# A change to a kernel

A Trainium2 kernel in raw Bass. Each change is traced through the code before it is run; then its result is given, and at the end why.

## The inputs

From the reference program:

~~~python
kernel_name = 'mk_adaln_d2_jaxref_r8_750dd2'
~~~

The reference program's inputs, by name, type and shape:

~~~text
L0_attn_x: float32 [16, 256, 128]
L0_attn_A: float32 [16]
L0_attn_W_b: float32 [16, 128]
L0_attn_b_b: float32 [16]
L0_attn_W_c: float32 [128, 16]
L0_attn_b_c: float32 [128]
L0_attn_D: float32 [128]
L0_attn_W_t: float32 [1, 128]
L0_attn_b_t: float32 [1]
L0_attn_W_o: float32 [128, 128]
L0_attn_b_o: float32 [128]
L0_ffn_gate_weight: float32 [8, 128]
L0_ffn_gate_up_proj: float32 [8, 256, 128]
L0_ffn_down_proj: float32 [8, 128, 128]
L0_ffn_similarity_matrix: float32 [8, 8]
L0_c: float32 [16, 128]
L0_wmod: float32 [128, 768]
L1_attn_w_q: float32 [128, 128]
L1_attn_w_k: float32 [128, 128]
L1_attn_w_v: float32 [128, 128]
L1_attn_w_o: float32 [128, 128]
L1_attn_rel_emb: float32 [65, 8]
L1_ffn_Wr1: float32 [128, 32]
L1_ffn_br1: float32 [32]
L1_ffn_Wr2: float32 [32, 8]
L1_ffn_br2: float32 [8]
L1_ffn_Ws1: float32 [128, 512]
L1_ffn_bs1: float32 [512]
L1_ffn_Ws2: float32 [512, 128]
L1_ffn_bs2: float32 [128]
L1_ffn_We1: float32 [8, 128, 512]
L1_ffn_be1: float32 [8, 512]
L1_ffn_We2: float32 [8, 512, 128]
L1_ffn_be2: float32 [8, 128]
L1_c: float32 [16, 128]
L1_wmod: float32 [128, 768]
~~~

## The kernel

This version passes the check below. Parts that the changes do not touch are left out, as marked.

~~~python
from contextlib import ExitStack
import concourse.bass as bass
from concourse import mybir
F32 = mybir.dt.float32
BF16 = mybir.dt.bfloat16
U32 = mybir.dt.uint32
ALU = mybir.AluOpType
ACT = mybir.ActivationFunctionType
AX = mybir.AxisListType.X
P = 128
B, S, D = 16, 256, 128
TOK = B * S
NT = TOK // P
CH = 512
NC = TOK // CH
TPC = CH // P
# ... lines 17 to 20 left out
NEG = -1e18
E = 8
F0 = 128
# ... lines 24 to 30 stand in the diff
PH = HS // 4
BLK = S // REL
BX = 2 * REL - 1
BQ = 2 * REL
BG = 8
PQ = S + P
PX = PQ + REL
RING = 5
HALF = 12
VW = HD + 1
# ... lines 41 to 43 left out
GT = 256
UT = 4
NG = (2 * TOK + E * (GT - 1)) // GT
FULL = (NG - 1) // UT
# ... lines 48 to 53 stand in the diff
        def sb(name, shape, dt=F32):
            return ctx.enter_context(nc.sbuf_tensor("sb_" + name, shape, dt))
        def sem(name):
            return ctx.enter_context(nc.semaphore(name))
        bank = [ctx.enter_context(nc.psum_tensor(f"bank{i}", [P, 512], F32)) for i in range(8)]
        def scratch(name, shape, dt=F32):
            return nc.dram_tensor(name, shape, dt).ap()
        X = sb("X", [P, NT, D])
        GATE = sb("GATE", [P, 2, B, D])
        ident = sb("ident", [P, P])
        identb = sb("identb", [P, P], BF16)
        ones = sb("ones", [P, P])
        cT = sb("cT", [P, 2, B])
        scT = sb("scT", [P, 2, B])
        MOD = sb("MOD", [P, 2, 6, B])
# ... lines 69 to 82 left out
            def take(self, n, dt=F32):
                words = n if dt == F32 else (n + 1) // 2
                v = arena[:, self.at:self.at + words]
                self.at += words
                assert self.at <= ARENA, self.at * 4
                return v if dt == F32 else v.bitcast(BF16)
        R = Region()
        hT = R.take(TOK)
        ACC = R.take(NT * D).rearrange("p (t d) -> p t d", t=NT)
        dense_base = R.at
        R = Region(dense_base)
# ... lines 94 to 111 left out
        R = Region(dense_base)
        gateT = R.take(E)
        sim = R.take(E * E).rearrange("p (i j) -> p i j", i=E)
        iota = R.take(E)
        NE = NT * E
        def table(n=NE):
            return R.take(n)
        LG, PR, EQ, OH1, OH2, CD, WT = [table().rearrange("p (t e) -> p t e", t=NT) for _ in range(7)]
        m1, m2, ssum, idx, w1, w2 = [table(NT) for _ in range(6)]
# ... lines 121 to 131 left out
        moe0_end = R.at
        R = Region(moe_base)
        Wr1 = R.take(32)
        Wr2 = R.take(E)
        br1 = R.take(1)
        RT1 = R.take(2 * CH).rearrange("p (s n) -> p s n", s=2)
# ... lines 138 to 149 stand in the diff
        moe_units = R.at
        HM1 = R.take(2 * KB1 * CH).rearrange("p (s k n) -> p s k n", s=2, k=KB1)
        R = Region(moe_units)
        HMT = R.take(2 * KB1 * GT).rearrange("p (s k n) -> p s k n", s=2, k=KB1)
        XR = R.take(UT * 2 * RW).rearrange("p (s r n) -> p s r n", s=UT, r=2)
# ... lines 155 to 158 left out
        R = Region(dense_base)
# ... lines 160 to 171 left out
        R = Region(0)
        BH, BL = [[R.take(P // 2 * BQ, BF16).rearrange("p (m q) -> p m q", q=BQ) for _ in range(2)] for _ in range(2)]
        PT = R.take(HS * PX).rearrange("p (h q) -> p h q", h=HS)
# ... lines 175 to 188 left out
        CTS = [TMP[:, 0, :], TMP[:, 1, :]] + [XN[:, k, :, :].rearrange("p t d -> p (t d)") for k in range(2)]
# ... lines 190 to 192 left out
        R = Region(0)
        C1 = R.take(TOK)
        R1 = R.take(TOK)
        R = Region(early)
# ... lines 197 to 202 left out
        gD = scratch("gates", [4, B, D])
        qD = scratch("q_parts", [H, 32, TOK], BF16)
        kD = scratch("k_parts", [H, 32, TOK], BF16)
# ... lines 206 to 213 stand in the diff
        s_set = sem("s_set")
        s_cm = sem("s_cm")
        s_mod = sem("s_mod")
# ... lines 217 to 225 left out
        s_m1 = sem("s_m1")
# ... lines 227 to 234 left out
        s_wm = [sem("s_wm0"), sem("s_wm1")]
        s_lg = sem("s_lg")
        s_el = sem("s_el")
# ... lines 238 to 293 left out
        s_relu = sem("s_relu")
        s_pad = sem("s_pad")
        s_back = sem("s_back")
        s_rows = sem("s_rows")
        s_ids = sem("s_ids")
        s_tot = sem("s_tot")
        s_rank = sem("s_rank")
        s_dest = sem("s_dest")
        s_disp = sem("s_disp")
# ... lines 303 to 314 left out
        s_yl = [sem(f"s_yl{c}") for c in range(NC)]
        s_turn = sem("s_turn")
        s_y1 = sem("s_y1")
# ... lines 318 to 323 stand in the diff
            if isinstance(v, int) and v <= 0:
                return
            eng.wait_ge(s, v)
        @block.sync
        def _(sp):
            n = [0]
            def const(dst, src):
                sp.dma_start(dst, src).then_inc(s_const, 16)
                n[0] += 1
            sp.dma_start(cT[:, :, :], A["cT"]).then_inc(s_cw, 16)
            sp.dma_start(wmod[:, :, :], A["wmod"]).then_inc(s_cw, 16)
            for c in range(NC):
                sp.dma_start(X[:, c * TPC:(c + 1) * TPC, :],
                             A["x"][c * CH:(c + 1) * CH, :].rearrange("(t p) d -> p t d", p=P)).then_inc(s_x[c], 16)
# ... lines 338 to 342 left out
            const(small[:, 0:1], A["bb8"])
            const(small[:, 1:2], A["A8"])
            const(small[:, 2:3], A["bt"])
            const(small[:, 3:4], A["Dv"])
            const(bcol[:, :], A["bc"])
# ... lines 348 to 356 stand in the diff
                sp.dma_start(dst, src).then_inc(s_tab, 16)
            sp.wait_ge(s_gg, 1)
            sp.dma_start(gD.rearrange("g b f -> b g f"), GG[:, :, :]).then_inc(s_gst, 16)
# ... lines 360 to 365 stand in the diff
            def w0_load(e, k):
                sp.dma_start(W0[:, k, :], A["w0"][e]).then_inc(s_w[0][k], 16)
            w0_load(0, 0)
# ... lines 369 to 374 left out
            sp.dma_start(GATE[:, :, :, :].rearrange("p g b f -> p (g b f)"),
                         gD[2:4].rearrange("g b f -> (g b f)").partition_broadcast(P)).then_inc(s_gld, 16)
            for dst, src in ((Wqkv[:, :, :], A["wqkv"]), (ropes[:, :, :], A["ropes"]), (rel0[:, :], A["rel0"]),
                             (relv[:, :], A["rel0r"])):
                sp.dma_start(dst, src).then_inc(s_wp, 16)
            def load_pair(i, k):
                at = i * CH
# ... lines 382 to 409 left out
            def store_values(i):
                for w in range(4):
                    s, hb = w % 2, w // 2
                    sp.wait_ge(s_pe, i * 4 + w + 1)
                    at = i * CH + s * S
                    for j in (3, 2, 1, 0):
                        src = CTS[w][32 * j:32 * j + VW, :].rearrange("v (g q) -> v g q", g=2)
# ... lines 417 to 419 left out
            def store_relative(i):
                sp.wait_ge(s_re, i * 4 + 4)
                for s in range(2):
                    for t in (1, 0):
                        for j in range(4):
                            for c in range(2):
                                at = i * CH + s * S + t * P + 32 * j + 16 * c
# ... lines 427 to 450 left out
            values = cD.rearrange("(h v) t -> h v t", v=VW)
            sp.dma_start(DN[0:H * (NP - 1), :], values[:, HD, 0:part].rearrange("h (c t) -> c h t", c=NP - 1)
                         ).then_inc(s_din, 16)
            sp.dma_start(selp[:, :, :], A["selp"]).then_inc(s_wo, 16)
            sp.dma_start(woT1[:, :], A["woT1"]).then_inc(s_wo, 16)
            for k, (lo, hi) in enumerate(((0, 2 * CH), (2 * CH, part))):
                sp.dma_start(C1[:, lo:hi], values[:, 0:HD, lo:hi]).then_inc(s_cin[k], 16)
# ... lines 458 to 461 left out
            sp.dma_start(DN7[0:H, :], values[:, HD, part:TOK]).then_inc(s_din7, 16)
            sp.dma_start(chunk(C1, NP - 1), values[:, 0:HD, part:TOK]).then_inc(s_cin[2], 16)
            store_relative(NP - 1)
            sp.wait_ge(s_rst, 16 * 32 * NP)
            sp.dma_start(chunk(R1, NP - 1), chunk(rD, NP - 1)).then_inc(s_cin[2], 16)
# ... lines 467 to 482 stand in the diff
                load_tile(k, k)
            def next_tiles(i, n):
# ... lines 485 to 492 left out
            for c in range(NC):
                for k in range(2):
                    at = k * TOK + c * CH
                    sp.dma_start(YG[k][:, c * TPC:(c + 1) * TPC, :],
                                 yD[at:at + CH, :].rearrange("(t p) d -> p t d", p=P)).then_inc(s_yl[c], 16)
# ... lines 498 to 503 left out
        def _(pool):
# ... lines 505 to 549 left out
            def join(c):
                pool.wait_ge(s_cin[0 if c < 2 else 1 if c < NC - 1 else 2], 32)
                nc.gpsimd.tensor_tensor(chunk(C1, c), chunk(C1, c), chunk(R1, c), ALU.add).then_inc(s_cr, 1)
# ... lines 553 to 558 left out
            join(NC - 1)
            for c in (NC - 2, NC - 1):
# ... lines 561 to 575 stand in the diff
                for r in range(2):
                    nc.gpsimd.indirect_dma_start(
                        yD[:, :], bass.IndirectOffsetOnAxis(ap=rid[:, k, r:r + 1], axis=0),
                        YS[:, k, r, :], None).then_inc(s_yo[k], 16)
            with pool.Fori(0, FULL) as i:
                for k in range(UT):
# ... lines 582 to 588 stand in the diff
                nc.gpsimd.tensor_tensor(YG[1][:, cs, :], YG[1][:, cs, :],
                                        w2[:, cs].unsqueeze(2).to_broadcast([P, TPC, D]), ALU.mult).then_inc(s_y2, 1)
        @block.scalar
        def _(act):
            act.wait_ge(s_cw, 32)
            nc.scalar.activation(scT[:, :, :], cT[:, :, :], ACT.Silu).then_inc(s_cm, 1)
            def layer_norm(n, then=None):
                l, first = n // 2, 3 * (n % 2)
                act.wait_ge(s_mv, (n + 1) * NC)
                nc.scalar.activation(SD[:, :], MV[:, :, 1], ACT.Sqrt, bias=epsc[:, :]).then_inc(s_sd, 1)
                for c in range(NC):
                    act.wait_ge(s_tr, n * NC + c + 1)
                    for s in range(2):
                        b = 2 * c + s
                        ins = nc.scalar.activation(hT[:, b * S:(b + 1) * S], bank[c % 2][:, s * S:(s + 1) * S],
                                                   ACT.Identity, scale=MOD[:, l, first + 1, b:b + 1],
                                                   bias=MOD[:, l, first, b:b + 1])
                    ins.then_inc(s_hT, 1)
                    if then:
                        then(c)
            layer_norm(0)
            for h in range(2):
                act.wait_ge(s_ssm, h + 1)
                nc.scalar.activation(EZ[:, h, :], bank[2 + h][:, S:2 * S], ACT.Exp, scale=-1.0,
                                     bias=small[:, 4:5]).then_inc(s_ez, 1)
            for h in range(2):
                act.wait_ge(s_sig, h + 1)
                nc.scalar.activation(AE[:, h, :], SIG[:, h, :], ACT.Exp, scale=small[:, 5:6],
                                     bias=small[:, 6:7]).then_inc(s_ae, 1)
# ... lines 618 to 644 left out
            def values_out(i):
                for w in range(4):
                    act.wait_ge(s_pv, i * 4 + w + 1)
                    wait(act, s_cst[w % 2], 16 * 8 * i)
                    nc.scalar.copy(CTS[w], bank[5 + w % 2][:, :]).then_inc(s_pe, 1)
            def exponentials(i):
                for r in range(24):
                    act.wait_ge(s_r2, i * 24 + r + 1)
                    half, part, a = r // HALF, r % HALF // 4, r % 4
                    if part < 2:
                        h = 4 * (2 * half + part) + a
                        dst, q = PT[:, 2 * h:2 * h + 2, 0:S], S
                    else:
                        dst = PT[:, :, :].rearrange("p (m a s) q -> p m a s q", a=4, s=2)[:, 2 * half:2 * half + 2, a, :, S:PQ]
                        q = P
                    src = bank[r % RING][:, :].rearrange("p (h q) -> p h q", q=q)
                    if part == 2:
                        src = src.rearrange("p (m s) q -> p m s q", s=2)
                    nc.scalar.activation(dst, src, ACT.Exp).then_inc(s_ex, 1)
# ... lines 664 to 669 left out
            relative_out(NP - 1)
            def relu(c):
# ... lines 672 to 696 stand in the diff
                for b in range(KB1):
                    act.wait_ge(s_up[1], 2 * j + b // 2 + 1)
                    nc.scalar.activation(HMT[:, k % 2, b, :], bank[2 * (k % 2) + b // 2][:, b % 2 * GT:(b % 2 + 1) * GT],
                                         ACT.Silu, bias=W1[:, k, 2 * I1 + b:2 * I1 + b + 1]).then_inc(s_act[1], 1)
            for k in range(UT):
                hidden(k, k)
            with act.Fori(1, FULL) as i:
                for k in range(UT):
# ... lines 705 to 711 stand in the diff
                    T = c * TPC + t
                    ins = nc.scalar.activation(YG[0][:, T, :], YG[0][:, T, :], ACT.Copy, scale=w1[:, T:T + 1])
                ins.then_inc(s_y1, 1)
        @block.vector
        def _(dve):
            chain = [0]
            def link(ins):
                chain[0] += 1
                ins.then_inc(s_dv, 1)
                dve.wait_ge(s_dv, chain[0])
# ... lines 722 to 751 left out
            ins = v.scalar_tensor_tensor(out=GG[:, :, :].rearrange("p g f -> p (g f)"),
                                         in0=GT1[:, :, :].rearrange("p g f -> p (g f)"), scalar=-1.0,
                                         in1=GG[:, :, :].rearrange("p g f -> p (g f)"), op0=ALU.add, op1=ALU.mult)
            ins.then_inc(s_gg, 1)
            dve.wait_ge(s_m1, 1)
# ... lines 757 to 763 stand in the diff
                    wait(dve, s_tr, n * NC + c - 1)
                    for t in range(TPC):
                        T = c * TPC + t
# ... lines 767 to 772 stand in the diff
                for b in range(2):
                    gate = GATE[:, g, 2 * c + b, :].unsqueeze(1).to_broadcast([P, 2, D])
                    ins = v.tensor_tensor(t4[:, b], src[:, b], gate, ALU.mult)
                ins.then_inc(s_gt, 1)
            def add_gated(c, src, g, done):
# ... lines 778 to 788 left out
            for c in range(NC):
# ... lines 790 to 794 left out
                v.tensor_tensor(x4, x4, TMP[:, c % 2, 0:2 * D].rearrange("p (b f) -> p b f", b=2).unsqueeze(2)
                                .to_broadcast([P, 2, 2, D]), ALU.add).then_inc(s_x0, 1)
            for h in range(2):
                dve.wait_ge(s_ez, h + 1)
                link(v.tensor_scalar(SIG[:, h, :], EZ[:, h, :], 1.0, None, ALU.add))
                v.reciprocal(SIG[:, h, :], SIG[:, h, :]).then_inc(s_sig, 1)
            for h in range(2):
                link(v.tensor_scalar(BU[:, h, :], bank[2 + h][:, 0:S], small[:, 0:1], None, ALU.add))
                dve.wait_ge(s_ae, h + 1)
                v.tensor_tensor_scan(HSC[:, h, :], AE[:, h, :], BU[:, h, :], 0.0, ALU.mult, ALU.add).then_inc(s_hs, 1)
# ... lines 805 to 810 left out
                    statistics(c - 1)
            dve.wait_ge(s_yr, NC)
# ... lines 813 to 848 stand in the diff
            v.tensor_tensor(w1[:, :], m1[:, :], ssum[:, :], ALU.mult)
            link(v.tensor_tensor(w2[:, :], m2[:, :], ssum[:, :], ALU.mult))
            v.tensor_tensor(OH1[:, :, :], OH1[:, :, :], bc_e(w1[:, :]), ALU.mult)
            link(v.tensor_tensor(OH2[:, :, :], OH2[:, :, :], bc_e(w2[:, :]), ALU.mult))
            link(v.tensor_tensor(WT[:, :, :], OH1[:, :, :], OH2[:, :, :], ALU.add))
# ... lines 854 to 877 left out
            def accumulate(m, u, j, src):
# ... lines 879 to 881 left out
                for t in range(TPC):
                    T = c * TPC + t
# ... lines 884 to 965 left out
            def maxima(i, banks):
                for r in banks:
                    half, part, a = r // HALF, r % HALF // 4, r % 4
                    at = 16 * half + 4 * a
                    dst = MX0[:, at + 2 * part:at + 2 * part + 2, :] if part < 2 else MX1[:, at:at + 4, :]
# ... lines 971 to 1000 left out
            v.reciprocal(DR[0:H * (NP - 1), :], DN[0:H * (NP - 1), :]).then_inc(s_dr, 1)
            dve.wait_ge(s_gld, 32)
            for c in range(NC + 1):
                if c == NC - 3:
                    dve.wait_ge(s_din7, 16)
                    v.reciprocal(DR7[0:H, :], DN7[0:H, :]).then_inc(s_dr, 1)
                if c < NC:
                    dve.wait_ge(s_cr, c + 1)
                    dve.wait_ge(s_db, c + 1)
                    wait(dve, s_y, NC + c - 1)
                    v.tensor_tensor(CX[:, c % 2, :], chunk(C1, c), bank[c % 2][:, :], ALU.mult).then_inc(s_cx, 1)
# ... lines 1012 to 1017 left out
                if c >= 2:
                    dve.wait_ge(s_yr, NC + c - 1)
# ... lines 1020 to 1064 stand in the diff
                dve.wait_ge(s_sdn, c + 1)
                acc = ACC[:, c * TPC:(c + 1) * TPC, :]
                ins = v.tensor_tensor(acc, bank[4 + c % 2][:, :].rearrange("p (t f) -> p t f", t=TPC),
                                      W1S[:, OB:OB + D].unsqueeze(1).to_broadcast([P, TPC, D]), ALU.add)
# ... lines 1069 to 1075 stand in the diff
            def tile_in(j, k):
                dve.wait_ge(s_xp, j + 1)
                if not isinstance(j, int) or j >= UT:
                    dve.wait_ge(s_yo[k], 32 * (j // UT) if isinstance(j, int) else step[0] * 32 + (32 if k < step[1] else 0))
                v.tensor_copy(rid[:, k, :].unsqueeze(2), XR[:, k, :, D:RW])
                wait(dve, s_up[1], 2 * (j - 1))
                v.tensor_copy(XT[:, k % 2, :], bank[4 + k % 2][:, 0:GT]).then_inc(s_xt, 1)
            def results(j, k):
                dve.wait_ge(s_dn[1], j + 1)
                v.tensor_tensor(YS[:, k, :, :], bank[6 + k % 2][:, 0:GT].rearrange("p (r n) -> p r n", r=2),
                                W1[:, k, OB:OB + D].unsqueeze(1).to_broadcast([P, 2, D]), ALU.add).then_inc(s_ys, 1)
# ... lines 1087 to 1111 left out
        def _(pe):
            mm = nc.tensor.matmul
# ... lines 1114 to 1116 left out
            for l in range(2):
                for m in range(6):
                    at = (l * 6 + m) * B
                    mm(bank[0][:, at:at + B], wmod[:, l, m * D:(m + 1) * D], scT[:, l, :], start=True, stop=True)
            for l in range(2):
                for g, m in ((0, 2), (1, 5)):
                    at = (2 * l + g) * D
# ... lines 1124 to 1128 left out
            def layer_norm(n, then=None):
                for c in range(NC):
                    pe.wait_ge(s_xn, n * NC + c + 1)
                    wait(pe, s_hT, n * NC + c - 1)
                    if n == 0 and c == 0:
                        pe.wait_ge(s_gg, 1)
                    for t in range(TPC):
                        ins = nc.tensor.transpose(bank[c % 2][:, t * P:(t + 1) * P], XN[:, c % 2, t, :], ident[:, :])
                    ins.then_inc(s_tr, 1)
                    if then:
                        then(c)
# ... lines 1140 to 1326 left out
            def pair(i, k, first=False, last=False):
                values = ((0, 1), (2, 3), (4, 5), (6, 7), (), ())
# ... lines 1329 to 1360 left out
            for c in range(NC + 1):
                if c < NC:
                    wait(pe, s_cx, c - 1)
# ... lines 1364 to 1370 left out
                if c:
                    k = (c - 1) % 2
                    pe.wait_ge(s_cx, c)
                    wait(pe, s_gt, NC + c - 2)
                    if c == 1:
                        pe.wait_ge(s_re, 4 * NP)
                    for t in range(TPC):
# ... lines 1378 to 1416 stand in the diff
                    for b in range(KB1):
                        if c:
                            pe.wait_ge(s_sact, (c - 1) * KB1 + b + 1)
                        elif b >= 3:
                            pe.wait_ge(s_relu, NC)
# ... lines 1422 to 1428 stand in the diff
                    for t in range(TPC):
                        for b in range(KB1):
                            ins = mm(bank[4 + (c - 1) % 2][:, t * D:(t + 1) * D],
# ... lines 1432 to 1434 left out
            def transpose_tile(j, k, arrived):
                pe.wait_ge(s_xr[k], arrived)
                wait(pe, s_xt, j - 1)
# ... lines 1438 to 1440 left out
            def up_tile(j, k, arrived):
                pe.wait_ge(s_xt, j + 1)
                pe.wait_ge(s_ew[k], arrived)
                for b in range(KB1):
                    if b % 2 == 0:
                        wait(pe, s_act[1], (j - 2) * KB1 + b + 2)
# ... lines 1447 to 1450 left out
            def down_tile(j, k):
                pe.wait_ge(s_act[1], (j + 1) * KB1)
                wait(pe, s_ys, j - 1)
                for r in range(2):
                    for b in range(KB1):
                        ins = mm(bank[6 + k % 2][:, r * D:(r + 1) * D], HMT[:, k % 2, b, r * P:(r + 1) * P],
                                 W1[:, k, I1 + b * D:I1 + (b + 1) * D], start=(b == 0), stop=(b == KB1 - 1),
                                 skip_group_check=True)
# ... lines 1459 to 1479 left out
def constants():
    import numpy as np
    k = {}
    k["ident"] = np.eye(P, dtype=np.float32)
    k["below"] = np.triu(np.ones((P, P), dtype=np.float32), 1)
    token = (np.arange(NT)[None, :] * P + np.arange(P)[:, None]).astype(np.float32)
# ... lines 1486 to 1493 stand in the diff
    rows[0, :, 0] = rows[1, :, 1] = 1
    for r, m in enumerate((0, 1, 2, 4, 5, 6)):
        rows[0, :, 2 + r, :, m] = 1
        rows[1, :, 2 + r, :, m + 1:4 if m < 4 else 8] = NEG
    rows = (rows.view(np.uint32) >> np.uint32(16)).astype(np.uint16).reshape(2, H, 8, TOK)
# ... lines 1499 to 1516 left out
def kernel(**inputs):
# ... lines 1518 to 1538 left out
    L["w0"] = np.concatenate([a["L0_ffn_gate_up_proj"].transpose(0, 2, 1), a["L0_ffn_down_proj"].transpose(0, 2, 1)],
                             axis=2)
# ... lines 1541 to 1563 left out
    bias = np.concatenate([a["L1_ffn_bs1"][None], a["L1_ffn_be1"]], axis=0).reshape(E + 1, KB1, P).transpose(0, 2, 1)
    below = np.concatenate([a["L1_ffn_bs2"][None], a["L1_ffn_be2"]], axis=0)[:, None, :].repeat(P, axis=1)
# ... lines 1566 to 1583 left out
~~~

## The check

Each version is built for the chip and then run in the instruction-level simulator with its race detector on. The run must end, and the outputs must be finite and agree with the reference within bounds. A version can fail by a data race, a semaphore race, a deadlock, NaN or inf, wrong values, a read of memory that it has not written, or a refusal by the build. The simulator fills memory that was never written with NaN and refuses most reads of bytes that still belong to an earlier tile.

## Change 1, to the kernel above

~~~diff
--- before.py
+++ after.py
@@ -24,7 +24,7 @@
 I1 = 512
 KB1 = I1 // P
 THRESHOLD = 0.7
-RANK_AT = 0
+RANK_AT = 2
 NP = B // 2
 HS = 2 * H
 QH = H // 4
@@ -48,6 +48,13 @@
 LAST = NG - FULL * UT
 RW = D + 1
 KT = TOK // GT
+GROUPS = 4
+GC = NC // GROUPS
+GN = GC * TPC
+GE = GN * E
+AREA = E * TOK
+PADS = 16
+PADR = (AREA + GT) // PADS
 def build(nc, A, out):
     ctx = ExitStack()
     with ctx:
@@ -138,12 +145,16 @@
         rowid = R.take(2 * NT).rearrange("p (k t) -> p k t", k=2)
         steps = R.take(2 * 64).rearrange("p (k n) -> p k n", k=2)
         below = R.take(P)
-        ME, IN, EX = [R.take(NE).rearrange("p (e t) -> p e t", e=E) for _ in range(3)]
-        tot, tiles, upto, offs = [R.take(E) for _ in range(4)]
-        cmp = R.take(64 * E)
+        restart = R.take(GE)
+        reach = R.take(E * KT).rearrange("p (e k) -> p e k", e=E)
+        ME, IN, EX = [R.take(NE).rearrange("p (g e t) -> p g e t", g=GROUPS, e=E) for _ in range(3)]
+        tot = R.take(GROUPS * E).rearrange("p (g e) -> p g e", g=GROUPS)
+        cum = R.take((GROUPS + 1) * E).rearrange("p (g e) -> p g e", g=GROUPS + 1)
+        tiles, upto, spare = [R.take(E) for _ in range(3)]
+        cmp, cmpd = [R.take(64 * E) for _ in range(2)]
         dest = [R.take(NT).bitcast(U32) for _ in range(2)]
-        texp = R.take(NG)
-        texpu = R.take(NG).bitcast(U32)
+        texp, tbase = [R.take(NG) for _ in range(2)]
+        texpu, tbaseu = [R.take(NG).bitcast(U32) for _ in range(2)]
         ROWS = [R.take(NT * RW).rearrange("p (t n) -> p t n", t=NT) for _ in range(2)]
         W1S = R.take(W1W)
         W1 = R.take(UT * W1W).rearrange("p (s n) -> p s n", s=UT)
@@ -206,8 +217,8 @@
         vD = scratch("v_rows", [TOK, H * VW])
         cD = scratch("context", [H * VW, TOK])
         rD = scratch("context_rel", [P, TOK])
-        xsD = scratch("dispatched_rows", [NG * GT, RW])
-        yD = scratch("expert_results", [2 * TOK + NG * GT // 8, D])
+        xsD = scratch("dispatched_rows", [AREA + GT, RW])
+        yD = scratch("expert_results", [2 * TOK + PADR, D])
         s_const = sem("s_const")
         s_cw = sem("s_cw")
         s_x = [sem(f"s_xin{c}") for c in range(NC)]
@@ -318,6 +329,8 @@
         s_y2 = sem("s_y2")
         s_fin = sem("s_fin")
         block = ctx.enter_context(nc.Block())
+        def rank_bank(g):
+            return bank[2 if g < 2 else 7]
         def chunk(ap, c):
             return ap[:, c * CH:(c + 1) * CH]
         def wait(eng, s, v):
@@ -348,9 +361,6 @@
             const(borow[0:1, :], A["bo"])
             const(blockmask[:, :], A["blockmask"])
             assert n[0] == 12
-            half = NG * GT // 8
-            for x in range(8):
-                sp.dma_start(xsD[x * half:(x + 1) * half, :], A["padding"]).then_inc(s_pad, 16)
             for dst, src in ((relk[:, :, :], A["relk"]), (GTf[:, :], A["gt"]), (rel0r[:, :], A["rel0r"]),
                              (rel0c[:, :], A["rel0c"]), (half_mask[:, :], A["lowrows"]), (groups[:, :], A["groups"]),
                              (qD[:, 3 * HD:32, :], A["qrows"]), (kD[:, 3 * HD:32, :], A["krows"])):
@@ -360,6 +370,8 @@
             sp.wait_ge(s_gst, 16)
             sp.dma_start(GATE[:, :, :, :].rearrange("p g b f -> p (g b f)"),
                          gD[0:2].rearrange("g b f -> (g b f)").partition_broadcast(P)).then_inc(s_gld, 16)
+            for x in range(PADS):
+                sp.dma_start(xsD[x * PADR:(x + 1) * PADR, :], A["padding"]).then_inc(s_pad, 16)
             sp.wait_ge(s_yr, NC)
             for dst, src in ((gateT[:, :], A["gateT"]), (sim[:, :, :], A["sim"]), (iota[:, :], A["iota"])):
                 sp.dma_start(dst, src).then_inc(s_wm[0], 16)
@@ -467,16 +479,18 @@
             for dst, src in ((Wr1[:, :], A["wr1"]), (Wr2[0:33, :], A["wr2"]), (br1[0:32, :], A["br1"]),
                              (iota[:, :], A["iota"])):
                 sp.dma_start(dst, src).then_inc(s_wm[1], 16)
-            for dst, src in ((rowid[:, :, :], A["rowid"]), (steps[:, :, :], A["steps"]), (below[:, :], A["below"])):
+            for dst, src in ((rowid[:, :, :], A["rowid"]), (steps[:, :, :], A["steps"]), (below[:, :], A["below"]),
+                             (restart[:, :], A["restart"]), (reach[:, :, :], A["reach"])):
                 sp.dma_start(dst, src).then_inc(s_wm[1], 16)
             sp.wait_ge(s_yr, 2 * NC)
             sp.dma_start(W1S[:, :], A["w1s"]).then_inc(s_sw, 16)
             def load_tile(j, k):
-                sp.dma_start(XR[:, k, :, :], xsD[bass.ds(j * GT, GT), :].rearrange("(r p) n -> p r n", p=P)
+                at = sp.value_load(tbaseu[0:1, bass.ds(j, 1)], min_val=0, max_val=AREA)
+                sp.dma_start(XR[:, k, :, :], xsD[bass.ds(at, GT), :].rearrange("(r p) n -> p r n", p=P)
                              ).then_inc(s_xr[k], 16)
                 e = sp.value_load(texpu[0:1, bass.ds(j, 1)], min_val=0, max_val=E - 1)
                 sp.dma_start(W1[:, k, :], A["w1"][bass.ds(e, 1)].rearrange("o p n -> p (o n)")).then_inc(s_ew[k], 16)
-            sp.wait_ge(s_dest, 3)
+            sp.wait_ge(s_dest, 2 * GROUPS + 1)
             sp.wait_ge(s_sdn, NC)
             sp.wait_ge(s_disp, 16 * 2 * NT)
             for k in range(UT):
@@ -561,15 +575,16 @@
                 residual(c, NC + c)
             pool.wait_ge(s_yr, 2 * NC)
             nc.gpsimd.memset(RT1[32:33, :, :], 1.0).then_inc(s_one, 1)
-            pool.wait_ge(s_pad, 16 * 8)
-            pool.wait_ge(s_rows, 2 * NC)
+            pool.wait_ge(s_pad, 16 * PADS)
             pool.wait_ge(s_ids, 1)
-            for k in range(2):
-                pool.wait_ge(s_dest, k + 1)
-                for t in range(NT):
-                    nc.gpsimd.indirect_dma_start(
-                        xsD[:, :], bass.IndirectOffsetOnAxis(ap=dest[k][:, t:t + 1], axis=0),
-                        ROWS[k][:, t, :], None).then_inc(s_disp, 16)
+            for g in range(GROUPS):
+                pool.wait_ge(s_rows, 2 * GC * (g + 1))
+                for k in range(2):
+                    pool.wait_ge(s_dest, 2 * g + k + 1)
+                    for t in range(g * GN, (g + 1) * GN):
+                        nc.gpsimd.indirect_dma_start(
+                            xsD[:, :], bass.IndirectOffsetOnAxis(ap=dest[k][:, t:t + 1], axis=0),
+                            ROWS[k][:, t, :], None).then_inc(s_disp, 16)
             def results_out(j, k):
                 pool.wait_ge(s_ys, j + 1)
                 pool.sem_inc(s_turn, 1)
@@ -582,7 +597,7 @@
                     results_out(i * UT + k, k)
             for k in range(LAST):
                 results_out(FULL * UT + k, k)
-            pool.wait_ge(s_lg, 4)
+            pool.wait_ge(s_lg, GROUPS + 3)
             for c in range(NC):
                 pool.wait_ge(s_yl[c], 32)
                 cs = slice(c * TPC, (c + 1) * TPC)
@@ -672,25 +687,35 @@
                 if c >= 0:
                     act.wait_ge(s_rh, c + 1)
                     wait(act, s_m1, c)
-                    nc.scalar.activation(RT1[0:32, c % 2, :], bank[3 + c % 2][0:32, :], ACT.Relu, bias=br1[0:32, :]
+                    nc.scalar.activation(RT1[0:32, c % 2, :], bank[3][0:32, :], ACT.Relu, bias=br1[0:32, :]
                                          ).then_inc(s_relu, 1)
-            act.wait_ge(s_wm[1], 16 * 7)
-            layer_norm(3, lambda c: relu(c - 1))
-            relu(NC - 1)
-            act.wait_ge(s_lg, 2)
-            nc.scalar.activation(PR[:, :, :], LG[:, :, :], ACT.Exp).then_inc(s_el, 1)
-            for c in range(NC):
+            act.wait_ge(s_wm[1], 16 * 9)
+            def rows_out(c):
                 act.wait_ge(s_back, c + 1)
                 for k in range(2):
                     nc.scalar.copy(ROWS[k][:, c * TPC:(c + 1) * TPC, 0:D],
-                                   bank[6 + c % 2][:, :].rearrange("p (t d) -> p t d", t=TPC)).then_inc(s_rows, 1)
+                                   bank[4 + c % 2][:, :].rearrange("p (t d) -> p t d", t=TPC)).then_inc(s_rows, 1)
+            def shares(g):
+                ts = slice(g * GN, (g + 1) * GN)
+                act.wait_ge(s_lg, g + 2)
+                nc.scalar.activation(PR[:, ts, :], LG[:, ts, :], ACT.Exp).then_inc(s_el, 1)
+            def routed(c):
+                if c >= 1:
+                    relu(c - 1)
+                    rows_out(c - 1)
+                if c in (4, 6):
+                    shares((c - 4) // 2)
+            layer_norm(3, routed)
+            routed(NC)
+            shares(2)
+            shares(3)
             for c in range(NC):
                 wait(act, s_sdn, c - 1)
                 for b in range(KB1):
                     act.wait_ge(s_sup, c * KB1 + b + 1)
                     nc.scalar.activation(HM1[:, c % 2, b, :], bank[b][:, :], ACT.Silu,
                                          bias=W1S[:, 2 * I1 + b:2 * I1 + b + 1]).then_inc(s_sact, 1)
-            act.wait_ge(s_lg, 3)
+            act.wait_ge(s_lg, GROUPS + 2)
             nc.scalar.activation(w2[:, :], m2[:, :], ACT.Exp).then_inc(s_el, 1)
             def hidden(j, k):
                 wait(act, s_dn[1], j - 1)
@@ -705,7 +730,7 @@
                     hidden(i * UT + k, k)
             for k in range(LAST):
                 hidden(FULL * UT + k, k)
-            act.wait_ge(s_lg, 4)
+            act.wait_ge(s_lg, GROUPS + 3)
             for c in range(NC):
                 act.wait_ge(s_yl[c], 32)
                 for t in range(TPC):
@@ -757,7 +782,7 @@
             for b in range(8):
                 v.tensor_scalar(ZM[:, b, :], bank[4][:, 0:D], blockmask[:, b:b + 1], None, ALU.mult)
             v.tensor_tensor(crow[0:1, :], bank[5][0:1, 0:D], borow[0:1, :], ALU.add).then_inc(s_zm, 1)
-            def normalise(n):
+            def normalise(n, then=None):
                 dve.wait_ge(s_sd, n + 1)
                 link(v.reciprocal(RSTD[:, :], SD[:, :]))
                 for c in range(NC):
@@ -767,6 +792,8 @@
                         ins = v.tensor_scalar(XN[:, c % 2, t, :], X[:, T, :], MV[:, T, 0:1], RSTD[:, T:T + 1],
                                               ALU.subtract, ALU.mult)
                     ins.then_inc(s_xn, 1)
+                    if then:
+                        then(c)
             def gated(c, src, g, u0):
                 wait(dve, s_yr, u0 + c - 1 if c >= 2 else 0)
                 t4 = TMP[:, c % 2, :].rearrange("p (b t f) -> p b t f", b=2, t=2)
@@ -813,36 +840,40 @@
             statistics(NC - 1)
             def bc_e(a):
                 return a.unsqueeze(2).to_broadcast([P, NT, E])
-            iota3 = iota[:, :].unsqueeze(1).to_broadcast([P, NT, E])
-            def pick(values, best, onehot):
-                link(v.tensor_reduce(best, values, AX, ALU.max))
-                link(v.tensor_tensor(EQ[:, :, :], values, bc_e(best), ALU.is_lt))
-                link(v.tensor_scalar(EQ[:, :, :], EQ[:, :, :], float(E), None, ALU.mult))
-                link(v.tensor_tensor(EQ[:, :, :], EQ[:, :, :], iota3, ALU.add))
-                link(v.tensor_reduce(idx[:, :], EQ[:, :, :], AX, ALU.min))
-                return v.tensor_tensor(onehot, iota3, bc_e(idx[:, :]), ALU.is_equal)
-            def softmax_shift(m):
-                lg = bank[2 if m else 6][:, 0:NE].rearrange("p (t e) -> p t e", t=NT)
-                link(v.tensor_reduce(m1[:, :], lg, AX, ALU.max))
-                v.tensor_tensor(LG[:, :, :], lg, bc_e(m1[:, :]), ALU.subtract).then_inc(s_lg, 1)
-            def softmax_end():
-                link(v.tensor_reduce(ssum[:, :], PR[:, :, :], AX, ALU.add))
-                link(v.reciprocal(ssum[:, :], ssum[:, :]))
-                link(v.tensor_tensor(PR[:, :, :], PR[:, :, :], bc_e(ssum[:, :]), ALU.mult))
-            def second(m):
-                link(v.tensor_tensor(CD[:, :, :], PR[:, :, :], OH1[:, :, :], ALU.subtract))
-                link(v.scalar_tensor_tensor(out=CD[:, :, :], in0=OH1[:, :, :], scalar=-4.0, in1=CD[:, :, :],
+            def iota_t(n):
+                return iota[:, :].unsqueeze(1).to_broadcast([P, n, E])
+            def bc_n(a, n):
+                return a.unsqueeze(2).to_broadcast([P, n, E])
+            def pick(values, best, onehot, ts, n):
+                eq = EQ[:, ts, :]
+                link(v.tensor_reduce(best[:, ts], values[:, ts, :], AX, ALU.max))
+                link(v.tensor_tensor(eq, values[:, ts, :], bc_n(best[:, ts], n), ALU.is_lt))
+                link(v.scalar_tensor_tensor(out=eq, in0=eq, scalar=float(E), in1=iota_t(n), op0=ALU.mult, op1=ALU.add))
+                link(v.tensor_reduce(idx[:, ts], eq, AX, ALU.min))
+                return v.tensor_tensor(onehot[:, ts, :], iota_t(n), bc_n(idx[:, ts], n), ALU.is_equal)
+            def softmax_shift(m, ts, n):
+                lg = (bank[6 + ts.start // GN % 2] if m else bank[6])[:, 0:n * E].rearrange("p (t e) -> p t e", t=n)
+                link(v.tensor_reduce(m1[:, ts], lg, AX, ALU.max))
+                v.tensor_tensor(LG[:, ts, :], lg, bc_n(m1[:, ts], n), ALU.subtract).then_inc(s_lg, 1)
+            def softmax_end(ts, n):
+                link(v.tensor_reduce(ssum[:, ts], PR[:, ts, :], AX, ALU.add))
+                link(v.reciprocal(ssum[:, ts], ssum[:, ts]))
+                link(v.tensor_tensor(PR[:, ts, :], PR[:, ts, :], bc_n(ssum[:, ts], n), ALU.mult))
+            def second(ts, n):
+                link(v.tensor_tensor(CD[:, ts, :], PR[:, ts, :], OH1[:, ts, :], ALU.subtract))
+                link(v.scalar_tensor_tensor(out=CD[:, ts, :], in0=OH1[:, ts, :], scalar=-4.0, in1=CD[:, ts, :],
                                             op0=ALU.mult, op1=ALU.add))
-                link(pick(CD[:, :, :], m, OH2[:, :, :]))
+                link(pick(CD, m2, OH2, ts, n))
             normalise(1)
             dve.wait_ge(s_wm[0], 16 * 3)
             dve.wait_ge(s_cnt, NC)
-            softmax_shift(0)
+            every = slice(0, NT)
+            softmax_shift(0, every, NT)
             dve.wait_ge(s_el, 1)
-            softmax_end()
-            link(pick(PR[:, :, :], m1[:, :], OH1[:, :, :]))
+            softmax_end(every, NT)
+            link(pick(PR, m1, OH1, every, NT))
             v.tensor_reduce(cnt[:, :], OH1[:, :, :].rearrange("p t e -> p e t"), AX, ALU.add).then_inc(s_oh, 1)
-            second(m2[:, :])
+            second(every, NT)
             link(v.tensor_tensor(ssum[:, :], m1[:, :], m2[:, :], ALU.add))
             link(v.tensor_scalar(ssum[:, :], ssum[:, :], 1e-12, None, ALU.max))
             link(v.reciprocal(ssum[:, :], ssum[:, :]))
@@ -1020,45 +1051,65 @@
                     statistics(c - 2)
             dve.wait_ge(s_yr, 2 * NC)
             statistics(NC - 1)
-            normalise(3)
-            dve.wait_ge(s_wm[1], 16 * 7)
-            dve.wait_ge(s_m1, 1 + NC)
-            softmax_shift(1)
-            dve.wait_ge(s_el, 2)
-            softmax_end()
-            link(pick(PR[:, :, :], m1[:, :], OH1[:, :, :]))
-            second(m2[:, :])
+            def choose(g):
+                ts = slice(g * GN, (g + 1) * GN)
+                dve.wait_ge(s_m1, 1 + GC * (g + 1))
+                softmax_shift(1, ts, GN)
+                dve.wait_ge(s_el, g + 2)
+                softmax_end(ts, GN)
+                link(pick(PR, m1, OH1, ts, GN))
+                second(ts, GN)
+                link(v.tensor_tensor(ME[:, g, :, :].rearrange("p e t -> p t e"), OH1[:, ts, :], OH2[:, ts, :], ALU.add))
+                link(v.tensor_tensor_scan(IN[:, g, :, :].rearrange("p e t -> p (e t)"), restart[:, :],
+                                          ME[:, g, :, :].rearrange("p e t -> p (e t)"), 0.0, ALU.mult, ALU.add))
+                v.tensor_tensor(cum[:, g + 1, :].unsqueeze(2), cum[:, g, :].unsqueeze(2), IN[:, g, :, GN - 1:GN], ALU.add)
+                v.tensor_copy(tot[:, g, :].unsqueeze(2), IN[:, g, :, GN - 1:GN]).then_inc(s_tot, 1)
+                link(v.tensor_tensor(EX[:, g, :, :], IN[:, g, :, :], ME[:, g, :, :], ALU.subtract))
+            def destinations(g):
+                ts = slice(g * GN, (g + 1) * GN)
+                dve.wait_ge(s_rank, g + 1)
+                first = rank_bank(g)[:, GE:GE + E]
+                link(v.tensor_tensor(EX[:, g, :, :], EX[:, g, :, :], first.unsqueeze(2).to_broadcast([P, E, GN]), ALU.add))
+                for k, oh in ((0, OH1), (1, OH2)):
+                    if k:
+                        dve.wait_ge(s_dest, 2 * g + 1)
+                    link(v.tensor_tensor(EQ[:, ts, :], oh[:, ts, :], EX[:, g, :, :].rearrange("p e t -> p t e"), ALU.mult))
+                    link(v.tensor_reduce(idx[:, ts], EQ[:, ts, :], AX, ALU.add))
+                    v.tensor_copy(dest[k][:, ts], idx[:, ts]).then_inc(s_dest, 1)
+            def routing(c):
+                if c == 4:
+                    choose(0)
+                elif c == 6:
+                    destinations(0)
+                    choose(1)
+            dve.wait_ge(s_wm[1], 16 * 9)
             for k in range(2):
                 ins = v.tensor_copy(ROWS[k][:, :, D:RW], rowid[:, k, :].unsqueeze(2))
             ins.then_inc(s_ids, 1)
-            link(v.tensor_tensor(ME[:, :, :].rearrange("p e t -> p t e"), OH1[:, :, :], OH2[:, :, :], ALU.add))
-            for e in range(E):
-                ins = v.tensor_tensor_scan(IN[:, e, :], ones[:, 0:NT], ME[:, e, :], 0.0, ALU.mult, ALU.add)
-            link(ins)
-            v.tensor_copy(tot[:, :].unsqueeze(2), IN[:, :, NT - 1:NT]).then_inc(s_tot, 1)
-            link(v.tensor_tensor(EX[:, :, :], IN[:, :, :], ME[:, :, :], ALU.subtract))
-            dve.wait_ge(s_rank, 1)
+            link(v.tensor_scalar(cum[:, 0, :], iota[:, :], float(TOK // P), None, ALU.mult))
+            normalise(3, routing)
+            destinations(1)
+            for g in range(2, GROUPS):
+                choose(g)
+                destinations(g)
+            total = rank_bank(GROUPS - 1)[:, GE + E:GE + 2 * E]
             c3 = cmp[:, 0:E * KT].rearrange("p (e k) -> p e k", e=E)
-            link(v.tensor_tensor(c3, bank[6][:, E:2 * E].unsqueeze(2).to_broadcast([P, E, KT]),
-                                 steps[:, 1, 0:KT].unsqueeze(1).to_broadcast([P, E, KT]), ALU.is_gt))
+            link(v.tensor_tensor(c3, total.unsqueeze(2).to_broadcast([P, E, KT]), reach[:, :, :], ALU.is_gt))
             link(v.tensor_reduce(tiles[:, :], c3, AX, ALU.add))
+            v.tensor_scalar(spare[:, :], tiles[:, :], -1.0, float(KT), ALU.mult, ALU.add)
             link(v.tensor_tensor_scan(upto[:, :], ones[:, 0:E], tiles[:, :], 0.0, ALU.mult, ALU.add))
-            link(v.tensor_tensor(offs[:, :], upto[:, :], tiles[:, :], ALU.subtract))
-            link(v.scalar_tensor_tensor(out=offs[:, :], in0=offs[:, :], scalar=float(GT), in1=bank[6][:, 0:E],
-                                        op0=ALU.mult, op1=ALU.add))
-            link(v.tensor_tensor(EX[:, :, :], EX[:, :, :], offs[:, :].unsqueeze(2).to_broadcast([P, E, NT]), ALU.add))
-            for k, oh in ((0, OH1), (1, OH2)):
-                if k:
-                    dve.wait_ge(s_dest, 1)
-                link(v.tensor_tensor(EQ[:, :, :], oh[:, :, :], EX[:, :, :].rearrange("p e t -> p t e"), ALU.mult))
-                link(v.tensor_reduce(idx[:, :], EQ[:, :, :], AX, ALU.add))
-                v.tensor_copy(dest[k][:, :], idx[:, :]).then_inc(s_dest, 1)
             c3 = cmp[:, 0:NG * E].rearrange("p (n e) -> p n e", e=E)
+            d3 = cmpd[:, 0:NG * E].rearrange("p (n e) -> p n e", e=E)
             link(v.tensor_tensor(c3, upto[:, :].unsqueeze(1).to_broadcast([P, NG, E]),
                                  steps[:, 0, 0:NG].unsqueeze(2).to_broadcast([P, NG, E]), ALU.is_le))
-            link(v.tensor_reduce(texp[:, :], c3, AX, ALU.add))
-            link(v.tensor_scalar(texp[:, :], texp[:, :], float(E - 1), None, ALU.min))
-            v.tensor_copy(texpu[:, :], texp[:, :]).then_inc(s_dest, 1)
+            v.tensor_reduce(texp[:, :], c3, AX, ALU.add)
+            link(v.tensor_tensor(d3, c3, spare[:, :].unsqueeze(1).to_broadcast([P, NG, E]), ALU.mult))
+            v.tensor_scalar(texp[:, :], texp[:, :], float(E - 1), None, ALU.min)
+            link(v.tensor_reduce(tbase[:, :], d3, AX, ALU.add))
+            v.tensor_copy(texpu[:, :], texp[:, :])
+            link(v.tensor_tensor(tbase[:, :], tbase[:, :], steps[:, 0, 0:NG], ALU.add))
+            link(v.tensor_scalar(tbase[:, :], tbase[:, :], float(AREA // GT), float(GT), ALU.min, ALU.mult))
+            v.tensor_copy(tbaseu[:, :], tbase[:, :]).then_inc(s_dest, 1)
             link(v.tensor_tensor(m2[:, :], m2[:, :], m1[:, :], ALU.subtract))
             v.tensor_scalar(m2[:, :], m2[:, :], 0.5, None, ALU.mult).then_inc(s_lg, 1)
             for c in range(NC):
@@ -1069,7 +1120,7 @@
                 ins.then_inc(s_sout, 1)
                 dve.wait_ge(s_sout, c + 1)
                 add_gated(c, acc.rearrange("p (b t) f -> p b t f", b=2), 1, s_res)
-            dve.wait_ge(s_el, 3)
+            dve.wait_ge(s_el, GROUPS + 2)
             link(v.tensor_scalar(ssum[:, :], w2[:, :], 1.0, None, ALU.add))
             link(v.reciprocal(w1[:, :], ssum[:, :]))
             v.tensor_tensor(w2[:, :], w2[:, :], w1[:, :], ALU.mult).then_inc(s_lg, 1)
@@ -1378,39 +1429,48 @@
                         ins = mm(bank[6 + k][:, t * D:(t + 1) * D], CX[:, k, t * P:(t + 1) * P], woT1[:, :],
                                  start=True, stop=True)
                     ins.then_inc(s_y, 1)
+            def back(c):
+                if c >= 2:
+                    pe.wait_ge(s_rows, 2 * (c - 1))
+                for t in range(TPC):
+                    T = c * TPC + t
+                    ins = nc.tensor.transpose(bank[4 + c % 2][:, t * P:(t + 1) * P], hT[:, T * P:(T + 1) * P],
+                                              ident[:, :])
+                ins.then_inc(s_back, 1)
+            def ranks(g):
+                pe.wait_ge(s_tot, g + 1)
+                at = rank_bank(g)[:, GE:GE + E]
+                mm(at, below[:, :], tot[:, g, :], start=True, stop=False, skip_group_check=True)
+                ins = mm(at, ones[:, :], cum[:, g, :], start=False, stop=True, skip_group_check=True)
+                if g == GROUPS - 1:
+                    at = rank_bank(g)[:, GE + E:GE + 2 * E]
+                    ins = mm(at, ones[:, :], cum[:, GROUPS, :], start=True, stop=True, skip_group_check=True)
+                ins.then_inc(s_rank, 1)
             def route(c):
                 if 1 <= c <= NC:
                     pe.wait_ge(s_hT, 3 * NC + c)
-                    wait(pe, s_relu, c - 2)
-                    mm(bank[3 + (c - 1) % 2][0:32, :], Wr1[:, :], chunk(hT, c - 1), start=True, stop=True
+                    wait(pe, s_relu, c - 1)
+                    mm(bank[3][0:32, :], Wr1[:, :], chunk(hT, c - 1), start=True, stop=True
                        ).then_inc(s_rh, 1)
+                    back(c - 1)
                 if c == 2:
                     pe.wait_ge(s_one, 1)
                 if c >= 2:
                     pe.wait_ge(s_relu, c - 1)
+                    g = (c - 2) // GC
+                    if g >= 2:
+                        pe.wait_ge(s_lg, g)
                     for t in range(TPC):
                         T = (c - 2) * TPC + t
-                        ins = mm(bank[2][:, T * E:(T + 1) * E], RT1[0:33, (c - 2) % 2, t * P:(t + 1) * P],
-                                 Wr2[0:33, :], start=True, stop=True)
+                        ins = mm(bank[6 + g % 2][:, T % GN * E:(T % GN + 1) * E], RT1[0:33, (c - 2) % 2, t * P:(t + 1) * P],
+                                 Wr2[0:33, :], start=True, stop=True, skip_group_check=True)
                     ins.then_inc(s_m1, 1)
-            pe.wait_ge(s_wm[1], 16 * 7)
+                if c in (5, 7, 9):
+                    ranks((c - 5) // 2)
+            pe.wait_ge(s_wm[1], 16 * 9)
             layer_norm(3, route)
             route(NC)
             route(NC + 1)
-            for c in range(NC):
-                if c >= 2:
-                    pe.wait_ge(s_rows, 2 * (c - 1))
-                for t in range(TPC):
-                    T = c * TPC + t
-                    ins = nc.tensor.transpose(bank[6 + c % 2][:, t * P:(t + 1) * P], hT[:, T * P:(T + 1) * P],
-                                              ident[:, :])
-                ins.then_inc(s_back, 1)
-            def ranks():
-                pe.wait_ge(s_tot, 1)
-                pe.wait_ge(s_rows, 2 * NC)
-                mm(bank[6][:, 0:E], below[:, :], tot[:, :], start=True, stop=True, skip_group_check=True)
-                mm(bank[6][:, E:2 * E], ones[:, :], tot[:, :], start=True, stop=True, skip_group_check=True
-                   ).then_inc(s_rank, 1)
             pe.wait_ge(s_sw, 16)
             for c in range(NC + 1):
                 if c < NC:
@@ -1422,7 +1482,9 @@
                         mm(bank[b][:, :], W1S[:, b * P:(b + 1) * P], chunk(hT, c), start=True, stop=True
                            ).then_inc(s_sup, 1)
                 if c == RANK_AT:
-                    ranks()
+                    ranks(GROUPS - 1)
+                if c == 1:
+                    pe.wait_ge(s_rows, 2 * NC)
                 if c:
                     pe.wait_ge(s_sact, c * KB1)
                     wait(pe, s_sout, c - 2)
@@ -1486,8 +1548,11 @@
     k["rowid"] = np.stack([token, token + np.float32(TOK)], axis=1)
     count = np.arange(64, dtype=np.float32)
     k["steps"] = np.tile(np.stack([count, count * np.float32(GT)])[None], (P, 1, 1))
-    k["padding"] = np.zeros((NG * GT // 8, RW), dtype=np.float32)
-    k["padding"][:, D] = 2 * TOK + np.arange(NG * GT // 8)
+    k["padding"] = np.zeros((PADR, RW), dtype=np.float32)
+    k["padding"][:, D] = 2 * TOK + np.arange(PADR)
+    k["restart"] = np.tile((np.arange(GE) % GN != 0).astype(np.float32), (P, 1))
+    reach = np.arange(E, dtype=np.float32)[:, None] * np.float32(TOK) + np.arange(KT, dtype=np.float32) * np.float32(GT)
+    k["reach"] = np.tile(reach[None], (P, 1, 1))
     k["blockmask"] = np.repeat(np.eye(8, dtype=np.float32), N, axis=0)
     k["iota"] = np.tile(np.arange(E, dtype=np.float32), (P, 1))
     rows = np.zeros((2, H, 8, B, BLK, REL), dtype=np.float32)
~~~

### Trace

1. The diff, hunk by hunk.
 - Constants: RANK_AT goes from 0 to 2. New values are GROUPS=4, GC=2, GN=8, GE=64, AREA=32768, PADS=16, PADR=33024/16=2064.
 - Arena: restart, reach, cum, spare, cmpd, tbase and tbaseu are new. ME/IN/EX become [g,e,t], and offs goes.
 - Scratch: xsD gets AREA+GT rows and yD gets 8192+2064.
 - `rank_bank`: bank 2 for g<2, else bank 7.
 - SP: padding moves later (16 DMAs), s_wm[1] gets 9 loads, and `load_tile` reads its base from tbaseu.
 - Pool: scatters run per group, and the s_lg count changes.
 - ACT: relu uses bank 3 only, rows_out uses banks 4/5, and shares run per group.
 - DVE: choose/destinations run per group, with a new tile table.
 - PE: back and ranks move inside route, and logits use banks 6/7.
 - constants(): padding, restart and reach.

2. Counts.
 - s_lg: layer 0 gives 1, four groups give 5, m2 gives 6, w2 gives 7. The waits g+2, GROUPS+2=6 and GROUPS+3=7 match.
 - s_el: 1, then 2..5, then 6. The DVE waits g+2 and 6 match.
 - s_dest: two per group is 8, plus 1 is 9, which SP awaits.
 - s_wm[1]: 4+5=9 loads. s_rows ends at 16, and Pool's 4(g+1) covers chunks 2g and 2g+1. s_disp is 64·16=1024.

3. Can the interleaved pipeline deadlock? In route(4), `s_relu, c - 1` needs 3, met by relu(2) in routed(3). back(3) needs s_rows 4, met by rows_out(1). routed(4) runs relu(3) and rows_out(3) before shares(0), which needs s_lg 2. DVE's choose(0) needs s_m1≥3, met by logits of chunks 0 and 1 in route(2) and route(3). route(5) then runs ranks(0) on s_tot 1, and DVE reaches destinations(0) at c=6 with s_rank 1. No cycle shows there.

4. The tail. route(8) needs s_lg 3, given by choose(1) at c=6. route(9) needs relu(7) from routed(NC), then s_tot 3 for ranks(2). choose(2) needs s_m1 7 (chunk 5, route(7)) and shares(2), which follows routed(NC). choose(3) needs s_m1 9. destinations(3) needs s_rank 4, given at shared c=2. Before that PE needs s_sact from chunks 0 and 1, which ACT gives without DVE; the s_sout wait starts at c=3. The pipeline drains.

5. Does bank 2 collide? ranks(1) waits for s_tot 2, which choose(1) raises after destinations(0) has read bank 2 through a `link`. The shared up matmul for c=0, b=2 overwrites bank 2, which destinations(1) reads. PE has passed s_tot 3 by then, and DVE raises it after destinations(1). Ordered.

6. Banks 6/7. Logits g=2 write bank 6 after s_lg 2, and g=3 write bank 7 after s_lg 3. ranks(2) writes bank 7 columns 64..71 after s_tot 3; DVE next reads bank 7 only after `dve.wait_ge(s_rank, g + 1)`. ranks(3) waits for s_tot 4, after the g=3 logits were read. A start flag clears the bank's bits, not data, as the Trainium skill's PSUM page states, so finished logits survive. The below/ones pair runs back to back, so its accumulation is intact.

7. Banks 3, 4, 5. rh of chunk c−1 waits for relu(c−2), so single bank 3 is free. back(c) waits for rows_out(c−2). Shared down at c=1 waits for `s_rows, 2 * NC` before using bank 4. All are held apart.

8. Arithmetic. cum[0]=32e on 128 partitions sums to 4096e. below plus cum[g] gives a unique row in each expert's area. restart is 0 at each t=0, so the scan restarts per expert. For tile n of expert e, tbase is n+16e−upto[e−1]. When every expert is exhausted, n+128−upto[7]≥128, so `float(AREA // GT)` clamps it to 128 and the base is 32768. The read ends at 33024, exactly xsD's size.

9. DVE hazards. texp's reduce is unlinked, but the following d3 is linked; spare precedes linked upto. idx is protected across k by the s_dest wait and across groups by different ts. cum[0], ROWS ids, restart and reach have `dve.wait_ge(s_wm[1], 16 * 9)` ahead of them. PSUM operands are at most one per instruction. The arena grows by a few KiB, but ARENA's value is left out, so no total can be formed.

10. Who writes the padding's result rows? Row x of xsD holds id 8192+(x mod 2064). All exhausted tiles load the same rows 32768..33023. 32768−15·2064=1808, so their ids are 10000..10255, the same 256 for each such tile. Within one tile the ids differ. Before, tiles lay side by side and ids repeated every 1248 rows, beyond four tiles (1024).

11. Is there more than one exhausted tile? NG=(8192+2040)//256=39. Used tiles are the sum of ceil(count/256), from 32 to 39, usually about 35 or 36. Two or more exhausted tiles are therefore very likely, though the drawn counts are not printed.

12. Does anything order the results of tiles j and j+1? results_out(j,k) waits for `s_ys, j + 1`, increments s_turn, then issues two scatters into yD with `.then_inc(s_yo[k], 16)`. s_ys speaks for YS being ready, not for an earlier scatter landing. The s_yo wait in tile_in is on slot k, so it guards tile j against j−4 only. With tiles 37 and 38, slots 1 and 2, both write yD rows 10000..10255, and the printed lines hold no wait between them. The Trainium skill's DMA page says two DMAs through the same engine or queue are not ordered without a completion semaphore. This is an unordered write pair on DRAM.

13. Can it corrupt the output? Both tiles are zero rows through expert 7, so the bytes agree, and the final loads read only rows below 8192. Values stay right; only the race detector can object. The dispatch scatters write unique rows, so their lack of waits makes no such pair.

14. Weighing. Semaphores, banks, ranks and tile bases hold. The one fault found is the shared pad rows of exhausted tiles, written by up to four scatter pairs in flight. It needs two exhausted tiles, which is likely, and a detector that resolves scattered rows. The forecast is a data race on yD, with a pass close behind, since the written bytes are equal and unread.

Verdict before the run: it fails with a data race (chance of passing: 47 in 100).

### Result

The version failed with a data race.

~~~text
RaceCondition: Single-core race (core 0)
WRITE(expert_results) without proper synchronization with prior op WRITE(expert_results) that updates s_yo3 to 272, but this WRITE only waited on s_yo3 >= 256. Both are SDMA packets (numbered per (queue, engine) ring, over the whole run, in the order their producers registered them): prior is packet #134 on SWDGE queue 0 (qPoolDynamic) engine 0; current is packet #136 on SWDGE queue 0 (qPoolDynamic) engine 8: different SDMA engines of one queue, and nothing but a waited semaphore orders packets across engines. Remedy: wait the earlier DMA's semaphore before issuing the later one, or keep every [cut]
Prior Instruction I-1618 :  PL DMACopy out=[dt.float32@expert_results_set:[[128, 10256], [1, 128]]] in=[dt.float32@sb_arena_set+32969:[[39424, 128], [1, 128]], dt.uint32@sb_arena_set+31687:[[39424, 128], [1, 1]], R[Pool_last_index_1616]] queue=qPoolDynamic mode=Copy oob_is_err=True cce_op=AluOpType.bypass single_packet=False ant_dge_precooked=False  update:S[s_yo3]+=16
Current Instruction I-1628 :  PL DMACopy out=[dt.float32@expert_results_set:[[128, 10256], [1, 128]]] in=[dt.float32@sb_arena_set+32201:[[39424, 128], [1, 128]], dt.uint32@sb_arena_set+31681:[[39424, 128], [1, 1]], R[Pool_last_index_1626]] queue=qPoolDynamic mode=Copy oob_is_err=True cce_op=AluOpType.bypass single_packet=False ant_dge_precooked=False  update:S[s_yo0]+=16
~~~

## Trying a fix

Step 12 found it. s_yo3 at 272 is tile 35's first scatter; the current write, tile 36's on s_yo0, follows a wait for 256, tile 31. Repair needs separate ids. Partial tiles can also repeat ids modulo 2064, so every dispatched row gets its own.

~~~diff
--- before.py
+++ after.py
@@ -55,5 +55,6 @@
 AREA = E * TOK
 PADS = 16
-PADR = (AREA + GT) // PADS
+TAIL = NG * GT - 2 * TOK
+PADR = (AREA + TAIL) // PADS
 def build(nc, A, out):
     ctx = ExitStack()
@@ -218,6 +219,6 @@
         cD = scratch("context", [H * VW, TOK])
         rD = scratch("context_rel", [P, TOK])
-        xsD = scratch("dispatched_rows", [AREA + GT, RW])
-        yD = scratch("expert_results", [2 * TOK + PADR, D])
+        xsD = scratch("dispatched_rows", [AREA + TAIL, RW])
+        yD = scratch("expert_results", [2 * TOK + AREA + TAIL, D])
         s_const = sem("s_const")
         s_cw = sem("s_cw")
@@ -372,5 +373,6 @@
                          gD[0:2].rearrange("g b f -> (g b f)").partition_broadcast(P)).then_inc(s_gld, 16)
             for x in range(PADS):
-                sp.dma_start(xsD[x * PADR:(x + 1) * PADR, :], A["padding"]).then_inc(s_pad, 16)
+                sp.dma_start(xsD[x * PADR:(x + 1) * PADR, :], A["padding"][x * PADR:(x + 1) * PADR, :]
+                             ).then_inc(s_pad, 16)
             sp.wait_ge(s_yr, NC)
             for dst, src in ((gateT[:, :], A["gateT"]), (sim[:, :, :], A["sim"]), (iota[:, :], A["iota"])):
@@ -486,5 +488,5 @@
             sp.dma_start(W1S[:, :], A["w1s"]).then_inc(s_sw, 16)
             def load_tile(j, k):
-                at = sp.value_load(tbaseu[0:1, bass.ds(j, 1)], min_val=0, max_val=AREA)
+                at = sp.value_load(tbaseu[0:1, bass.ds(j, 1)], min_val=0, max_val=AREA + TAIL - GT)
                 sp.dma_start(XR[:, k, :, :], xsD[bass.ds(at, GT), :].rearrange("(r p) n -> p r n", p=P)
                              ).then_inc(s_xr[k], 16)
@@ -1109,5 +1111,6 @@
             v.tensor_copy(texpu[:, :], texp[:, :])
             link(v.tensor_tensor(tbase[:, :], tbase[:, :], steps[:, 0, 0:NG], ALU.add))
-            link(v.tensor_scalar(tbase[:, :], tbase[:, :], float(AREA // GT), float(GT), ALU.min, ALU.mult))
+            link(v.tensor_scalar(tbase[:, :], tbase[:, :], float((AREA + TAIL) // GT - 1), float(GT), ALU.min,
+                                 ALU.mult))
             v.tensor_copy(tbaseu[:, :], tbase[:, :]).then_inc(s_dest, 1)
             link(v.tensor_tensor(m2[:, :], m2[:, :], m1[:, :], ALU.subtract))
@@ -1549,6 +1552,6 @@
     count = np.arange(64, dtype=np.float32)
     k["steps"] = np.tile(np.stack([count, count * np.float32(GT)])[None], (P, 1, 1))
-    k["padding"] = np.zeros((PADR, RW), dtype=np.float32)
-    k["padding"][:, D] = 2 * TOK + np.arange(PADR)
+    k["padding"] = np.zeros((AREA + TAIL, RW), dtype=np.float32)
+    k["padding"][:, D] = 2 * TOK + np.arange(AREA + TAIL)
     k["restart"] = np.tile((np.arange(GE) % GN != 0).astype(np.float32), (P, 1))
     reach = np.arange(E, dtype=np.float32)[:, None] * np.float32(TOK) + np.arange(KT, dtype=np.float32) * np.float32(GT)
~~~

At least 32 tiles are used, so tbase reaches at most 134 and the last read ends at row 34560, the new size, which 16 pieces of 2160 cover exactly. Ids run from 8192 to 42751, each once, so no two result scatters meet. SBUF and semaphore counts stay unchanged. Risks are the larger padding input, whose declaration is left out, and a second fault that the race hid. Chance of passing: 85 in 100.

The patched version passed the check.

The run confirms that the race is gone and that no second fault lay behind it in the check; the patched version was not run on a chip. The patch cures the fault: every dispatched row has its own result row, and no wait was added. It gives up DRAM: the padding table grows from 2064 to 34560 rows, `dispatched_rows` from 33024 to 34560 and `expert_results` from 10256 to 42752. The sentence "Repair needs separate ids" is too strict: a wait for the earlier tile's two scatters before the next tile's are issued would order the writes as well. No run tested the clamp hunk or the id hunk alone.

## Why change 1 failed

The deciding rule, in the message and the Trainium skill's DMA page, is that sharing a queue does not order DMAs across engines, while a waited completion semaphore does. `pool.wait_ge(s_ys, j + 1)` proves that YS is ready, not that the earlier scatter has landed. In the passing kernel, clashing tiles lay at least four apart, behind the slot wait.

On a chip (not run) only garbage rows clash: the final loads read rows below 8192, so only the checker objects.

The trace in hindsight. The forecast was right. Steps 10 to 12 decided it: repeated ids and no wait between neighbouring tiles' scatters.

Step 12 is false in "guards tile j against j−4 only": the waits accumulate, and the message shows tile 36 behind s_yo3 ≥ 256, which is tile 31, five back. Its example of tiles 37 and 38 is a sound pair; the reported one is 35 and 36. Whether those two were exhausted tiles or one was an expert's partial last tile depends on unprinted counts.

Step 10 does not ask whether an expert's partial last tile shares ids; it can, since 4096 mod 2064 = 2032. The patched version removes both kinds of repeat. For the same reason step 14 is false in "It needs two exhausted tiles", and its "the written bytes are equal" need not hold where tiles of two experts share an id; the rows are unread either way.

Step 4 is false in "which ACT gives without DVE": ACT reaches the shared loop only after `shares(3)`, which waits for the s_lg 5 of DVE's `choose(3)`. That comes before `destinations(3)`, so its conclusion stands.

Step 11 rested on a guess about counts, and step 9 left the arena's total open; the patched version, which leaves the arena as the change made it, passed. Step 14's doubt whether the detector resolves scattered rows is settled by the race together with the pass of the patched version, which leaves neighbouring tiles' scatters into the same tensor without a new wait.

To carry over. When a change spreads tiles over a sparser table, recompute which tiles now share dummy destination rows, and either give them rows of their own or check that a waited completion semaphore orders every such pair of scatters.
